# A change to a kernel

A Trainium2 kernel in Tile for eight cores. Each change is traced through the code before it is run; then its result is given, and at the end why.

## The inputs

From the reference program:

~~~python
kernel_name = 'mk_xattn_ffn_d1_seqx_r8_8fce42'
~~~

The reference program's inputs, by name, type and shape, before any split over the cores:

~~~text
x: bfloat16 [16, 128, 128]
ctx_1024: bfloat16 [16, 120, 128]
L0_xattn_Wq_c: bfloat16 [128, 128]
L0_xattn_bq_c: bfloat16 [128]
L0_xattn_Wk_s: bfloat16 [128, 128]
L0_xattn_bk_s: bfloat16 [128]
L0_xattn_Wv_s: bfloat16 [128, 128]
L0_xattn_bv_s: bfloat16 [128]
L0_xattn_Wq_s: bfloat16 [128, 128]
L0_xattn_bq_s: bfloat16 [128]
L0_xattn_Wk_c: bfloat16 [128, 128]
L0_xattn_bk_c: bfloat16 [128]
L0_xattn_Wv_c: bfloat16 [128, 128]
L0_xattn_bv_c: bfloat16 [128]
L0_xattn_Wg: bfloat16 [128, 256]
L0_xattn_bg: bfloat16 [128]
L0_ffn_gate_w: bfloat16 [128, 16]
L0_ffn_gate_b: bfloat16 [16]
L0_ffn_shared_wg: bfloat16 [128, 64]
L0_ffn_shared_wu: bfloat16 [128, 64]
L0_ffn_shared_wd: bfloat16 [64, 128]
L0_ffn_experts_wg: bfloat16 [16, 128, 64]
L0_ffn_experts_wu: bfloat16 [16, 128, 64]
L0_ffn_experts_wd: bfloat16 [16, 64, 128]
~~~

## The kernel

This version passes the check below. Parts that the changes do not touch are left out, as marked.

~~~python
import numpy as np
import ml_dtypes
from concourse import mybir, bass
from concourse.libnrt import PhysicalAddress, logical_to_physical_core_id, get_dma_mask_from_physical
ACT = mybir.ActivationFunctionType
ALU = mybir.AluOpType
AX = mybir.AxisListType
BF = mybir.dt.bfloat16
F32 = mybir.dt.float32
P = 128
L = 128
KC = 120
SC = float(1.0 / np.sqrt(128.0))
# ... lines 14 to 16 left out
def _interp_T():
    pos = (np.arange(L, dtype=np.float32) + 0.5) * np.float32(KC / L) - np.float32(0.5)
    pos = np.clip(pos, 0.0, KC - 1)
    lo = np.floor(pos).astype(np.int64)
    hi = np.minimum(lo + 1, KC - 1)
# ... lines 22 to 27 left out
def kernel(tc, ins, outs):
    nc = tc.nc
    V, S, T, G = nc.vector, nc.scalar, nc.tensor, nc.gpsimd
# ... lines 31 to 35 left out
    with tc.sbuf_pool(name="sb", bufs=1) as sb, tc.psum_pool(name="ps", bufs=1) as pp, \
            tc.manual_schedule(engines={ET.PE, ET.Activation, ET.DVE, ET.Pool, ET.SP}):
        PB = [pp.tile([P, 512], F32, tag=f"ps{i}", name=f"bank{i}") for i in range(8)]
        def st(shape, dt, name):
            return sb.tile(shape, dt, name=name)
        W, B = {}, {}
# ... lines 42 to 44 left out
        It = st([P, P], BF, "I")
        I = It[:]
        V.memset(It[:], 1.0)
        G.affine_select(out=It[:], in_=It[:], compare_op=ALU.is_equal, fill=0.0, base=0, pattern=[[-1, P]], channel_multiplier=1)
# ... lines 49 to 51 left out
        load(nc.sync, "X", ins["x"][:, :, :].rearrange("b l d -> l b d"), [P, 2, P], ld)
        load(nc.scalar, "C", ins["ctx_1024"][:, :, :].rearrange("b l d -> l b d"), [KC, 2, P], ld)
        X, C = [ld["X"][:, b, :] for b in range(2)], ld["C"]
        S.preload_act_table_set("exp_and_others")
        load(nc.gpsimd, "Wq_s", g("Wq_s")[:, :], [P, P], W)
        load(nc.gpsimd, "Wq_c", g("Wq_c")[:, :], [P, P], W)
        load(nc.gpsimd, "Wg", g("Wg")[:, :], [P, 256], W)
        load(nc.gpsimd, "Wv_c", g("Wv_c")[:, :], [P, P], W)
        load(nc.sync, "Wk_c", g("Wk_c")[:, :], [P, P], W)
        load(nc.sync, "bq_s", g("bq_s")[:].unsqueeze(1), [P, 1], B)
        load(nc.sync, "Wk_s", g("Wk_s")[:, :], [P, P], W)
        load(nc.sync, "bq_c", g("bq_c")[:].unsqueeze(1), [P, 1], B)
        load(nc.sync, "Wv_s", g("Wv_s")[:, :], [P, P], W)
        load(nc.sync, "MT", mt_d[0:KC, :], [KC, P], ld)
        load(nc.sync, "bv_c", g("bv_c")[:].unsqueeze(1), [P, 1], B)
        load(nc.sync, "bv_s", g("bv_s")[:].unsqueeze(1), [P, 1], B)
        load(nc.sync, "bg", g("bg")[:].unsqueeze(1), [P, 1], B)
        load(nc.sync, "WEG", f("experts_wg")[:, :, :].rearrange("e d i -> d e i"), [P, 16, 64], ld)
        load(nc.sync, "WEU", f("experts_wu")[:, :, :].rearrange("e d i -> d e i"), [P, 16, 64], ld)
        load(nc.sync, "GW", f("gate_w")[:, :], [P, 16], ld)
        load(nc.sync, "GB", f("gate_b")[:].unsqueeze(0), [1, 16], ld)
        load(nc.sync, "WSG", f("shared_wg")[:, :], [P, 64], ld)
        load(nc.sync, "WSU", f("shared_wu")[:, :], [P, 64], ld)
        load(nc.sync, "WED", f("experts_wd")[:, :, :].rearrange("e (i j) d -> (e i) j d", j=8), [P, 8, P], ld)
        ld["WSD"] = st([P, P], BF, "WSD")
        for b in range(2):
            nc.sync.dma_start(out=ld["WSD"][64 * b:64 * b + 64, :], in_=f("shared_wd")[:, :])
        MT, GW, GB, WSG, WSU, WSD, WED = (ld[k] for k in ("MT", "GW", "GB", "WSG", "WSU", "WSD", "WED"))
        wgf = ld["WEG"][:].rearrange("d e i -> d (e i)").rearrange("d (p j) -> d j p", j=8)
        wuf = ld["WEU"][:].rearrange("d e i -> d (e i)").rearrange("d (p j) -> d j p", j=8)
        mhalf = st([P, 1], F32, "mhalf")
        G.memset(mhalf[:], -0.5)
        stt = {}
        for n in range(2):
            for b in range(2):
                s = stt[n, b] = st([P, 9], F32, f"st{n}{b}")
                V.memset(s[:, 6:8], 0.0)
                V.memset(s[:, 8:9], 128.0 * 1e-5)
        ones = st([1, P], BF, "ones")
        V.memset(ones[:], 1.0)
        R = st([P, 5, P], BF, "R")
        V.tensor_scalar(R[:, 0, :], I, -1.0, None, op0=ALU.mult)
        V.tensor_copy(R[:, 2, :], I)
        V.tensor_copy(R[:, 3, :], I)
        IP = st([P, P], BF, "IP")
        V.tensor_copy(IP[:].rearrange("p (t h) -> p t h", t=2), I.rearrange("p (h t) -> p t h", t=2))
        mvs, rss = {}, {}
        def bn(n, b, src):
            V.bn_stats(stt[n, b][:, 0:6], src)
        def aggr(n, b):
            mvs[n, b] = st([P, 2], F32, f"mv{n}{b}")
            V.bn_aggr(mvs[n, b][:], stt[n, b][:])
        for n in range(2):
            for b in range(2):
                rss[n, b] = st([P, 1], F32, f"rs{n}{b}")
        def power(n, b):
            G.tensor_tensor(rss[n, b][:], mvs[n, b][:, 1:2], mhalf[:], op=ALU.pow)
        def ln_apply(n, b, dst, src):
            V.tensor_scalar(dst, src, mvs[n, b][:, 0:1], rss[n, b][:], op0=ALU.subtract, op1=ALU.mult)
        XN = [st([P, P], BF, f"XN{b}") for b in range(2)]
        XT = [st([P, P], BF, f"XT{b}") for b in range(2)]
        CT = st([P, 2, KC], BF, "CT")
        A = [st([P, P], BF, f"A{k}") for k in range(2)]
        U = st([P, 2], BF, "U")
        G1 = st([P, 2, KC], BF, "G1")
        G2 = st([P, 2, KC], BF, "G2")
        RV1 = st([P, 2, P], BF, "RV1")
        RV2 = st([P, 2, P], BF, "RV2")
        NM1, NM2 = ([st([n, 1], F32, f"nm{k}{b}") for b in range(2)] for k, n in ((1, P), (2, KC)))
        Z1, Z2 = ([st([n, 1], F32, f"z{k}{b}") for b in range(2)] for k, n in ((1, P), (2, KC)))
        E1, E2 = ([st([n, P + KC - n], BF, f"E{k}{b}") for b in range(2)] for k, n in ((1, P), (2, KC)))
        M1, M2 = ([st([n, P], BF, f"M{k}{b}") for b in range(2)] for k, n in ((1, P), (2, KC)))
        T1, T2 = ([st([n, P], BF, f"T{k}{b}") for b in range(2)] for k, n in ((1, KC), (2, P)))
        VV1, VV2 = ([st([n, 2, P], BF, f"VV{k}{b}") for b in range(2)] for k, n in ((1, KC), (2, P)))
        TH, GD, X1 = ([st([P, P], F32, f"{n}{b}") for b in range(2)] for n in ("TH", "GD", "X1"))
        XC, DG, XB, XHT, WB = ([st([P, P], BF, f"{n}{b}") for b in range(2)] for n in ("XC", "DG", "XB", "XHT", "WB"))
        th, wt = ([st([P, 16], F32, f"{n}{b}") for b in range(2)] for n in ("th", "wt"))
        m8 = [st([P, 8], F32, f"m8{b}") for b in range(2)]
        den = [st([P, 1], F32, f"den{b}") for b in range(2)]
        wn = [st([P, 16, 8], BF, f"wn{b}") for b in range(2)]
        bh = [(b, h) for b in range(2) for h in range(2)]
        sl, hub, hm, H = ({k: st([P, 4, P], BF, f"{n}{k[0]}{k[1]}") for k in bh} for n in ("sl", "hub", "hm", "H"))
        HS, ss = st([P, P], BF, "HS"), st([P, P], BF, "ss")
        O = [st([P, P], BF, f"O{b}") for b in range(2)]
        every = [st([64, 8, 2 * P], BF, f"every{b}") for b in range(2)]
# ... lines 137 to 304 stand in the diff
            T.matmul(up001[:, 3, :], wgf[:, 7, :], XHT[0][:], start=True, stop=True)
            up101 = PB[6][0:P, 0:4 * P].rearrange("p (a q) -> p a q", a=4)
            T.matmul(up101[:, 0, :], wuf[:, 4, :], XHT[0][:], start=True, stop=True)
# ... lines 308 to 406 stand in the diff
            for arm in tc.SwitchCoreId([mybir.EngineType.Pool, mybir.EngineType.SP], n=128):
                rank = arm.logical % 8
                phys = [logical_to_physical_core_id(arm.logical - rank + r, arm.node_id_4, trn_type="TRN2") for r in range(8)]
                masks = [get_dma_mask_from_physical(p, phys[0]) for p in phys]
                pa = PhysicalAddress.from_phys(phys[0])
                for b in range(2):
                    for t in range(2):
                        cc.remote_dma(every[b][:, rank, P * t:P * t + P], O[b][64 * t:64 * t + 64, :], remote_sem=cc.sems[b], pid=pa.pnc, routing_id=pa.rid, dma_engine_mask=masks[rank])
                if rank == 0:
                    for b in range(2):
                        cc.wait_inc(cc.sems[b], 2 * sum(bin(m).count("1") for m in masks), acquire=[every[b][:]])
                        for q in range(0, 64, 32):
                            nc.sync.dma_start(out=out[:, :, :].rearrange("(r b) (h t) d -> b h r (t d)", b=2, t=2)[b, q:q + 32], in_=every[b][q:q + 32])
~~~

## The check

Each version is built for the chip and then run in the instruction-level simulator with its race detector on. The run must end, and the outputs must be finite and agree with the reference within bounds. A version can fail by a data race, a semaphore race, a deadlock, NaN or inf, wrong values, a read of memory that it has not written, or a refusal by the build. The simulator fills memory that was never written with NaN and refuses most reads of bytes that still belong to an earlier tile. Tile gives a tile its slot at its first write; tiles of one tag take their slots in the order in which the code first writes them, while other ready work may be reordered; a deadlock over slots is found when the kernel is built.

## Change 1, to the kernel above

~~~diff
--- before.py
+++ after.py
@@ -137,168 +137,159 @@
         def fill(z, n, cols=128):
             for _ in range(n):
                 T.matmul(z[:, 0:cols], I, FZ[:, 0:cols], start=True, stop=True)
-        bn(0, 0, X[0][:])
         fz = PB[0][:]
         fill(fz, 5, 512)
         cu = PB[1][0:P, 0:2 * KC].rearrange("p (a q) -> p a q", a=2)
         T.matmul(cu[:, 0, :], C[:, 0, :], I[0:KC, 0:KC], start=True, stop=True)
         T.matmul(cu[:, 1, :], C[:, 1, :], I[0:KC, 0:KC], start=True, stop=True)
         S.copy(CT[:], cu)
+        bn(0, 0, X[0][:])
+        aggr(0, 0)
+        bn(0, 1, X[1][:])
+        aggr(0, 1)
         u = PB[2][0:P, 0:2]
         T.matmul(u[:, 1:2], W["Wk_c"][:], B["bq_s"][:], start=True, stop=True)
         a2 = PB[3][0:P, 0:P]
         T.matmul(a2, W["Wq_s"][:], W["Wk_c"][:], start=True, stop=True)
+        power(0, 0)
+        S.mul(U[:, 1:2], u[:, 1:2], SC)
         S.mul(A[1][:], a2, SC)
-        S.mul(U[:, 1:2], u[:, 1:2], SC)
         a1 = PB[4][0:P, 0:P]
         T.matmul(a1, W["Wk_s"][:], W["Wq_c"][:], start=True, stop=True)
-        aggr(0, 0)
-        power(0, 0)
-        bn(0, 1, X[1][:])
-        S.mul(A[0][:], a1, SC)
-        aggr(0, 1)
         ln_apply(0, 0, XN[0][:], X[0][:])
         xt0 = PB[5][0:P, 0:P]
         T.matmul(xt0, XN[0][:], I, start=True, stop=True)
-        power(0, 1)
-        S.copy(XT[0][:], xt0)
+        V.tensor_copy(XT[0][:], xt0)
         g20 = PB[6][0:P, 0:KC]
         T.matmul(g20, A[1][:], CT[:, 0, :], start=True, stop=True)
         T.matmul(u[:, 0:1], W["Wk_s"][:], B["bq_c"][:], start=True, stop=True)
-        ln_apply(0, 1, XN[1][:], X[1][:])
+        S.mul(U[:, 0:1], u[:, 0:1], SC)
+        S.mul(A[0][:], a1, SC)
         wgt = PB[7][0:P, 0:2 * P].rearrange("p (a q) -> p a q", a=2)
         T.matmul(wgt[:, 0, :], W["Wg"][:, 0:P], I, start=True, stop=True)
         T.matmul(wgt[:, 1, :], W["Wg"][:, P:256], I, start=True, stop=True)
         g10 = PB[1][0:P, 0:KC]
         T.matmul(g10, A[0][:], CT[:, 0, :], start=True, stop=True)
-        V.tensor_copy(G1[:, 0, :], g10)
         S.copy(G2[:, 0, :], g20)
-        S.mul(U[:, 0:1], u[:, 0:1], SC)
         g11 = PB[3][0:P, 0:KC]
         T.matmul(g11, A[0][:], CT[:, 1, :], start=True, stop=True)
-        S.copy(R[:, 1:5:3, :], wgt)
         g21 = PB[4][0:P, 0:KC]
         T.matmul(g21, A[1][:], CT[:, 1, :], start=True, stop=True)
+        s20 = PB[2][0:KC, 0:P]
+        T.matmul(s20, U[:, 1:2].to_broadcast([P, KC]), XT[0][:], start=True, stop=False)
+        T.matmul(s20, G2[:, 0, :], XT[0][:], start=False, stop=True)
+        power(0, 1)
+        ln_apply(0, 1, XN[1][:], X[1][:])
+        S.copy(R[:, 1:5:3, :], wgt)
+        V.tensor_copy(G1[:, 0, :], g10)
         V.tensor_copy(G2[:, 1, :], g21)
-        s20 = PB[5][0:KC, 0:P]
-        T.matmul(s20, G2[:, 0, :], XT[0][:], start=True, stop=False)
         S.copy(G1[:, 1, :], g11)
-        T.matmul(s20, U[:, 1:2].to_broadcast([P, KC]), XT[0][:], start=False, stop=True)
+        s10 = PB[5][0:P, 0:KC]
+        T.matmul(s10, U[:, 0:1].to_broadcast([P, P]), CT[:, 0, :], start=True, stop=False)
         xt1 = PB[6][0:P, 0:P]
         T.matmul(xt1, XN[1][:], I, start=True, stop=True)
-        s10 = PB[2][0:P, 0:KC]
-        T.matmul(s10, XT[0][:], G1[:, 0, :], start=True, stop=False)
-        T.matmul(s10, U[:, 0:1].to_broadcast([P, P]), CT[:, 0, :], start=False, stop=True)
+        T.matmul(s10, XT[0][:], G1[:, 0, :], start=False, stop=True)
         V.tensor_reduce(NM2[0][:], s20, axis=AX.X, op=ALU.max, negate=True)
+        V.tensor_reduce(NM1[0][:], s10, axis=AX.X, op=ALU.max, negate=True)
+        rv2 = PB[7][0:P, 0:2 * P].rearrange("p (a q) -> p a q", a=2)
+        T.matmul(rv2, W["Wv_c"][:], R[:, 3:5, :], start=True, stop=True)
+        V.tensor_copy(RV2[:], rv2)
+        S.copy(XT[1][:], xt1)
+        s11 = PB[1][0:P, 0:KC]
+        T.matmul(s11, U[:, 0:1].to_broadcast([P, P]), CT[:, 1, :], start=True, stop=False)
+        S.activation(E2[0][:], s20, ACT.Exp, bias=NM2[0][:], accum_out=Z2[0][:])
+        rv1 = PB[3][0:P, 0:2 * P].rearrange("p (a q) -> p a q", a=2)
+        T.matmul(rv1, W["Wv_s"][:], R[:, 0:2, :], start=True, stop=True)
+        s21 = PB[4][0:KC, 0:P]
+        T.matmul(s21, U[:, 1:2].to_broadcast([P, KC]), XT[1][:], start=True, stop=False)
+        S.activation(E1[0][:], s10, ACT.Exp, bias=NM1[0][:], accum_out=Z1[0][:])
+        S.copy(RV1[:], rv1)
+        T.matmul(s11, XT[1][:], G1[:, 1, :], start=False, stop=True)
+        V.reciprocal(Z2[0][:], Z2[0][:])
+        T.matmul(s21, G2[:, 1, :], XT[1][:], start=False, stop=True)
+        v20 = PB[6][0:P, 0:2 * P].rearrange("p (a q) -> p a q", a=2)
+        T.matmul(v20, XT[0][:], RV2[:], start=True, stop=True)
+        V.tensor_reduce(NM2[1][:], s21, axis=AX.X, op=ALU.max, negate=True)
+        S.activation(E2[1][:], s21, ACT.Exp, bias=NM2[1][:], accum_out=Z2[1][:])
         with tc.collective(replica_groups=[list(range(8))], shared_outs=[every[0][:], every[1][:]], sems=2) as cc:
-            V.tensor_reduce(NM1[0][:], s10, axis=AX.X, op=ALU.max, negate=True)
-            S.copy(XT[1][:], xt1)
-            rv2 = PB[1][0:P, 0:2 * P].rearrange("p (a q) -> p a q", a=2)
-            T.matmul(rv2, W["Wv_c"][:], R[:, 3:5, :], start=True, stop=True)
-            V.tensor_copy(RV2[:], rv2)
-            rv1 = PB[7][0:P, 0:2 * P].rearrange("p (a q) -> p a q", a=2)
-            T.matmul(rv1, W["Wv_s"][:], R[:, 0:2, :], start=True, stop=True)
-            S.activation(E2[0][:], s20, ACT.Exp, bias=NM2[0][:], accum_out=Z2[0][:])
-            S.activation(E1[0][:], s10, ACT.Exp, bias=NM1[0][:], accum_out=Z1[0][:])
-            fill(fz, 2)
-            s11 = PB[3][0:P, 0:KC]
-            T.matmul(s11, XT[1][:], G1[:, 1, :], start=True, stop=False)
-            s21 = PB[4][0:KC, 0:P]
-            T.matmul(s21, G2[:, 1, :], XT[1][:], start=True, stop=False)
-            V.reciprocal(Z2[0][:], Z2[0][:])
-            T.matmul(s21, U[:, 1:2].to_broadcast([P, KC]), XT[1][:], start=False, stop=True)
-            V.tensor_reduce(NM2[1][:], s21, axis=AX.X, op=ALU.max, negate=True)
-            T.matmul(s11, U[:, 0:1].to_broadcast([P, P]), CT[:, 1, :], start=False, stop=True)
-            S.copy(RV1[:], rv1)
-            v20 = PB[6][0:P, 0:2 * P].rearrange("p (a q) -> p a q", a=2)
-            T.matmul(v20, XT[0][:], RV2[:], start=True, stop=True)
-            F0 = PB[5][0:P, 0:3 * P].rearrange("p (a q) -> p a q", a=3)
+            V.reciprocal(Z1[0][:], Z1[0][:])
+            V.tensor_reduce(NM1[1][:], s11, axis=AX.X, op=ALU.max, negate=True)
+            V.tensor_copy(VV2[0][:], v20)
+            G.tensor_tensor(M2[0][:], MT[:], Z2[0][:].to_broadcast([KC, P]), op=ALU.mult)
+            F0 = PB[2][0:P, 0:3 * P].rearrange("p (a q) -> p a q", a=3)
             T.matmul(F0, B["bv_c"][:].to_broadcast([P, P]), R[:, 2:5, :], start=True, stop=True)
             T.matmul(F0[:, 0:3:2, :], B["bv_s"][:].to_broadcast([P, P]), R[:, 0:2, :], start=False, stop=False, skip_group_check=True)
             T.matmul(F0[:, 2, :], B["bg"][:].to_broadcast([P, P]), I, start=False, stop=False, skip_group_check=True)
             T.matmul(F0[:, 1, :], I, X[0][:], start=False, stop=False, skip_group_check=True)
-            V.reciprocal(Z1[0][:], Z1[0][:])
-            G.tensor_tensor(M2[0][:], MT[:], Z2[0][:].to_broadcast([KC, P]), op=ALU.mult)
-            V.tensor_reduce(NM1[1][:], s11, axis=AX.X, op=ALU.max, negate=True)
-            V.tensor_copy(VV2[0][:], v20)
+            v10 = PB[7][0:KC, 0:2 * P].rearrange("p (a q) -> p a q", a=2)
+            T.matmul(v10, CT[:, 0, :], RV1[:], start=True, stop=True)
+            t20 = PB[5][0:P, 0:P]
+            T.matmul(t20, E2[0][:], M2[0][:], start=True, stop=True)
             G.tensor_tensor(M1[0][:], I, Z1[0][:].to_broadcast([P, P]), op=ALU.mult)
-            S.activation(E2[1][:], s21, ACT.Exp, bias=NM2[1][:], accum_out=Z2[1][:])
             V.reciprocal(Z2[1][:], Z2[1][:])
-            v10 = PB[1][0:KC, 0:2 * P].rearrange("p (a q) -> p a q", a=2)
-            T.matmul(v10, CT[:, 0, :], RV1[:], start=True, stop=True)
-            S.copy(VV1[0][:], v10)
-            t20 = PB[2][0:P, 0:P]
-            T.matmul(t20, E2[0][:], M2[0][:], start=True, stop=True)
-            v21 = PB[7][0:P, 0:2 * P].rearrange("p (a q) -> p a q", a=2)
+            V.tensor_copy(T2[0][:], t20)
+            v21 = PB[3][0:P, 0:2 * P].rearrange("p (a q) -> p a q", a=2)
             T.matmul(v21, XT[1][:], RV2[:], start=True, stop=True)
             t10 = PB[4][0:KC, 0:P]
             T.matmul(t10, E1[0][:], M1[0][:], start=True, stop=True)
-            G.tensor_tensor(M2[1][:], MT[:], Z2[1][:].to_broadcast([KC, P]), op=ALU.mult)
+            fill(fz, 2)
+            V.tensor_copy(T1[0][:], t10)
+            S.copy(VV1[0][:], v10)
+            S.activation(E1[1][:], s11, ACT.Exp, bias=NM1[1][:], accum_out=Z1[1][:])
+            fill(fz, 2)
             v11 = PB[6][0:KC, 0:2 * P].rearrange("p (a q) -> p a q", a=2)
             T.matmul(v11, CT[:, 1, :], RV1[:], start=True, stop=True)
-            S.activation(E1[1][:], s11, ACT.Exp, bias=NM1[1][:], accum_out=Z1[1][:])
-            V.tensor_copy(T2[0][:], t20)
-            V.tensor_copy(T1[0][:], t10)
-            S.copy(VV2[1][:], v21)
             T.matmul(F0[:, 2, :], T2[0][:], VV2[0][:, 1, :], start=False, stop=False, skip_group_check=True)
             T.matmul(F0[:, 0:2, :], T2[0][:], VV2[0][:, 0, :].unsqueeze(1).to_broadcast([P, 2, P]), start=False, stop=False, skip_group_check=True)
+            S.copy(VV2[1][:], v21)
             T.matmul(F0[:, 0:3:2, :], T1[0][:], VV1[0][:], start=False, stop=False, skip_group_check=True)
-            t21 = PB[2][0:P, 0:P]
+            S.activation(TH[0][:], F0[:, 2, :], ACT.Tanh, scale=0.5)
+            S.copy(VV1[1][:], v11)
+            G.tensor_tensor(M2[1][:], MT[:], Z2[1][:].to_broadcast([KC, P]), op=ALU.mult)
+            t21 = PB[5][0:P, 0:P]
             T.matmul(t21, E2[1][:], M2[1][:], start=True, stop=True)
-            V.reciprocal(Z1[1][:], Z1[1][:])
-            F1 = PB[1][0:P, 0:3 * P].rearrange("p (a q) -> p a q", a=3)
+            F1 = PB[7][0:P, 0:3 * P].rearrange("p (a q) -> p a q", a=3)
             T.matmul(F1, B["bv_c"][:].to_broadcast([P, P]), R[:, 2:5, :], start=True, stop=True)
             T.matmul(F1[:, 0:3:2, :], B["bv_s"][:].to_broadcast([P, P]), R[:, 0:2, :], start=False, stop=False, skip_group_check=True)
             T.matmul(F1[:, 2, :], B["bg"][:].to_broadcast([P, P]), I, start=False, stop=False, skip_group_check=True)
             T.matmul(F1[:, 1, :], I, X[1][:], start=False, stop=False, skip_group_check=True)
+            V.reciprocal(Z1[1][:], Z1[1][:])
             V.tensor_scalar(M1[1][:], I, Z1[1][:], None, op0=ALU.mult)
-            S.activation(TH[0][:], F0[:, 2, :], ACT.Tanh, scale=0.5)
+            t11 = PB[4][0:KC, 0:P]
+            T.matmul(t11, E1[1][:], M1[1][:], start=True, stop=True)
             V.tensor_copy(T2[1][:], t21)
             V.scalar_tensor_tensor(GD[0][:], TH[0][:], 1.0, F0[:, 0, :], op0=ALU.add, op1=ALU.mult)
-            t11 = PB[4][0:KC, 0:P]
-            T.matmul(t11, E1[1][:], M1[1][:], start=True, stop=True)
-            V.scalar_tensor_tensor(X1[0][:], GD[0][:], -0.5, F0[:, 1, :], op0=ALU.mult, op1=ALU.add)
-            bn(1, 0, X1[0][:])
-            S.copy(VV1[1][:], v11)
-            fill(fz, 2)
-            aggr(1, 0)
             T.matmul(F1[:, 2, :], T2[1][:], VV2[1][:, 1, :], start=False, stop=False, skip_group_check=True)
             T.matmul(F1[:, 0:2, :], T2[1][:], VV2[1][:, 0, :].unsqueeze(1).to_broadcast([P, 2, P]), start=False, stop=False, skip_group_check=True)
             S.copy(T1[1][:], t11)
             T.matmul(F1[:, 0:3:2, :], T1[1][:], VV1[1][:], start=False, stop=False, skip_group_check=True)
             S.activation(TH[1][:], F1[:, 2, :], ACT.Tanh, scale=0.5)
-            fy = PB[3][:]
+            V.scalar_tensor_tensor(X1[0][:], GD[0][:], -0.5, F0[:, 1, :], op0=ALU.mult, op1=ALU.add)
+            S.preload_act_table_set("silu_and_others")
+            bn(1, 0, X1[0][:])
+            aggr(1, 0)
+            power(1, 0)
+            fy = PB[1][:]
             fill(fy, 4, 512)
-            power(1, 0)
             V.scalar_tensor_tensor(GD[1][:], TH[1][:], 1.0, F1[:, 0, :], op0=ALU.add, op1=ALU.mult)
-            fill(fz, 2)
+            lg = PB[1][0:P, 0:2 * 16].rearrange("p (a q) -> p a q", a=2)
+            T.matmul(lg, ones[:], GB[:].unsqueeze(1).to_broadcast([1, 2, 16]), start=True, stop=True)
             V.tensor_scalar(XC[0][:], X1[0][:], mvs[1, 0][:, 0:1], None, op0=ALU.subtract)
             V.scalar_tensor_tensor(X1[1][:], GD[1][:], -0.5, F1[:, 1, :], op0=ALU.mult, op1=ALU.add)
-            lg = PB[0][0:P, 0:2 * 16].rearrange("p (a q) -> p a q", a=2)
-            T.matmul(lg, ones[:], GB[:].unsqueeze(1).to_broadcast([1, 2, 16]), start=True, stop=True)
+            fill(fz, 2)
             V.tensor_scalar(DG[0][:], IP[:], rss[1, 0][:], None, op0=ALU.mult)
-            bn(1, 1, X1[1][:])
-            G.tensor_copy(XB[0][:], X1[0][:])
-            aggr(1, 1)
-            V.tensor_scalar(XC[1][:], X1[1][:], mvs[1, 1][:, 0:1], None, op0=ALU.subtract)
+            xh0 = PB[0][0:P, 0:P]
+            T.matmul(xh0, XC[0][:], DG[0][:], start=True, stop=True)
             lh = PB[3][0:P, 0:2 * 16].rearrange("p (a q) -> p a q", a=2)
             T.matmul(lh, ones[:], GB[:].unsqueeze(1).to_broadcast([1, 2, 16]), start=True, stop=True)
-            xh0 = PB[7][0:P, 0:P]
-            T.matmul(xh0, XC[0][:], DG[0][:], start=True, stop=True)
-            V.tensor_copy(XB[1][:], X1[1][:])
-            power(1, 1)
-            S.preload_act_table_set("silu_and_others")
+            bn(1, 1, X1[1][:])
             S.copy(XHT[0][:], xh0)
             T.matmul(lh[:, 0, :], XHT[0][:], GW[:], start=False, stop=True, skip_group_check=True)
+            aggr(1, 1)
+            power(1, 1)
+            V.tensor_copy(XB[1][:], X1[1][:])
             T.matmul(lg[:, 0, :], XHT[0][:], GW[:], start=False, stop=True, skip_group_check=True)
-            S.activation(th[0][:], lh[:, 0, :], ACT.Tanh, scale=0.5)
-            V.max(m8[0][:], lg[:, 0, :])
-            V.tensor_scalar(DG[1][:], IP[:], rss[1, 1][:], None, op0=ALU.mult)
-            G.tensor_scalar(th[0][:], th[0][:], 1.0, None, op0=ALU.add)
-            V.scalar_tensor_tensor(wt[0][:], lg[:, 0, :], m8[0][:, 1:2], th[0][:], op0=ALU.is_ge, op1=ALU.mult, accum_out=den[0][:])
-            V.reciprocal(den[0][:], den[0][:])
-            G.tensor_tensor(wn[0][:], wt[0][:].unsqueeze(2).to_broadcast([P, 16, 8]), den[0][:].unsqueeze(2).to_broadcast([P, 16, 8]), op=ALU.mult)
-            up001 = PB[2][0:P, 0:4 * P].rearrange("p (a q) -> p a q", a=4)
+            up001 = PB[5][0:P, 0:4 * P].rearrange("p (a q) -> p a q", a=4)
             T.matmul(up001[:, 0, :], wgf[:, 4, :], XHT[0][:], start=True, stop=True)
             T.matmul(up001[:, 1, :], wgf[:, 5, :], XHT[0][:], start=True, stop=True)
             T.matmul(up001[:, 2, :], wgf[:, 6, :], XHT[0][:], start=True, stop=True)
@@ -308,99 +299,108 @@
             T.matmul(up101[:, 1, :], wuf[:, 5, :], XHT[0][:], start=True, stop=True)
             T.matmul(up101[:, 2, :], wuf[:, 6, :], XHT[0][:], start=True, stop=True)
             T.matmul(up101[:, 3, :], wuf[:, 7, :], XHT[0][:], start=True, stop=True)
+            V.tensor_scalar(XC[1][:], X1[1][:], mvs[1, 1][:, 0:1], None, op0=ALU.subtract)
+            S.activation(th[0][:], lh[:, 0, :], ACT.Tanh, scale=0.5)
+            S.activation(sl[0, 1][:], up001, ACT.Silu)
+            V.max(m8[0][:], lg[:, 0, :])
+            V.tensor_scalar(DG[1][:], IP[:], rss[1, 1][:], None, op0=ALU.mult)
             xh1 = PB[4][0:P, 0:P]
             T.matmul(xh1, XC[1][:], DG[1][:], start=True, stop=True)
-            S.activation(sl[0, 1][:], up001, ACT.Silu)
-            up000 = PB[5][0:P, 0:4 * P].rearrange("p (a q) -> p a q", a=4)
+            V.tensor_scalar(th[0][:], th[0][:], 1.0, None, op0=ALU.add)
+            V.scalar_tensor_tensor(wt[0][:], lg[:, 0, :], m8[0][:, 1:2], th[0][:], op0=ALU.is_ge, op1=ALU.mult, accum_out=den[0][:])
+            V.reciprocal(den[0][:], den[0][:])
+            up000 = PB[2][0:P, 0:4 * P].rearrange("p (a q) -> p a q", a=4)
             T.matmul(up000[:, 0, :], wgf[:, 0, :], XHT[0][:], start=True, stop=True)
             T.matmul(up000[:, 1, :], wgf[:, 1, :], XHT[0][:], start=True, stop=True)
             T.matmul(up000[:, 2, :], wgf[:, 2, :], XHT[0][:], start=True, stop=True)
             T.matmul(up000[:, 3, :], wgf[:, 3, :], XHT[0][:], start=True, stop=True)
             S.copy(XHT[1][:], xh1)
-            up100 = PB[1][0:P, 0:4 * P].rearrange("p (a q) -> p a q", a=4)
+            G.tensor_copy(XB[0][:], X1[0][:])
+            up100 = PB[7][0:P, 0:4 * P].rearrange("p (a q) -> p a q", a=4)
             T.matmul(up100[:, 0, :], wuf[:, 0, :], XHT[0][:], start=True, stop=True)
             T.matmul(up100[:, 1, :], wuf[:, 1, :], XHT[0][:], start=True, stop=True)
             T.matmul(up100[:, 2, :], wuf[:, 2, :], XHT[0][:], start=True, stop=True)
             T.matmul(up100[:, 3, :], wuf[:, 3, :], XHT[0][:], start=True, stop=True)
             T.matmul(lg[:, 1, :], XHT[1][:], GW[:], start=False, stop=True, skip_group_check=True)
+            S.activation(sl[0, 0][:], up000, ACT.Silu)
+            T.matmul(lh[:, 1, :], XHT[1][:], GW[:], start=False, stop=True, skip_group_check=True)
             V.tensor_tensor(hm[0, 1][:], sl[0, 1][:], up101, op=ALU.mult)
-            V.max(m8[1][:], lg[:, 1, :])
-            T.matmul(lh[:, 1, :], XHT[1][:], GW[:], start=False, stop=True, skip_group_check=True)
-            hs = PB[7][0:P, 0:2 * P].rearrange("p (a q) -> p a q", a=2)
+            S.activation(th[1][:], lh[:, 1, :], ACT.Tanh, scale=0.5)
+            hs = PB[0][0:P, 0:2 * P].rearrange("p (a q) -> p a q", a=2)
             T.matmul(hs[0:64, 0, :], WSG[:], XHT[0][:], start=True, stop=True)
             T.matmul(hs[64:128, 0, :], WSG[:], XHT[1][:], start=True, stop=True)
             T.matmul(hs[0:64, 1, :], WSU[:], XHT[0][:], start=True, stop=True)
             T.matmul(hs[64:128, 1, :], WSU[:], XHT[1][:], start=True, stop=True)
-            S.activation(sl[0, 0][:], up000, ACT.Silu)
-            S.activation(th[1][:], lh[:, 1, :], ACT.Tanh, scale=0.5)
+            G.tensor_tensor(wn[0][:], wt[0][:].unsqueeze(2).to_broadcast([P, 16, 8]), den[0][:].unsqueeze(2).to_broadcast([P, 16, 8]), op=ALU.mult)
+            S.activation(ss[:], hs[:, 0, :], ACT.Silu)
+            V.max(m8[1][:], lg[:, 1, :])
             V.tensor_tensor(hm[0, 0][:], sl[0, 0][:], up100, op=ALU.mult)
-            G.tensor_scalar(th[1][:], th[1][:], 1.0, None, op0=ALU.add)
-            V.scalar_tensor_tensor(wt[1][:], lg[:, 1, :], m8[1][:, 1:2], th[1][:], op0=ALU.is_ge, op1=ALU.mult, accum_out=den[1][:])
-            wb0 = PB[2][0:P, 0:P]
+            wb0 = PB[5][0:P, 0:P]
             T.matmul(wb0, wn[0][:].rearrange("p e i -> p (e i)"), I, start=True, stop=True)
-            S.activation(ss[:], hs[:, 0, :], ACT.Silu)
             up011 = PB[4][0:P, 0:4 * P].rearrange("p (a q) -> p a q", a=4)
             T.matmul(up011[:, 0, :], wgf[:, 4, :], XHT[1][:], start=True, stop=True)
             T.matmul(up011[:, 1, :], wgf[:, 5, :], XHT[1][:], start=True, stop=True)
             T.matmul(up011[:, 2, :], wgf[:, 6, :], XHT[1][:], start=True, stop=True)
             T.matmul(up011[:, 3, :], wgf[:, 7, :], XHT[1][:], start=True, stop=True)
-            up110 = PB[5][0:P, 0:4 * P].rearrange("p (a q) -> p a q", a=4)
+            G.tensor_scalar(th[1][:], th[1][:], 1.0, None, op0=ALU.add)
+            up110 = PB[2][0:P, 0:4 * P].rearrange("p (a q) -> p a q", a=4)
             T.matmul(up110[:, 0, :], wuf[:, 0, :], XHT[1][:], start=True, stop=True)
             T.matmul(up110[:, 1, :], wuf[:, 1, :], XHT[1][:], start=True, stop=True)
             T.matmul(up110[:, 2, :], wuf[:, 2, :], XHT[1][:], start=True, stop=True)
             T.matmul(up110[:, 3, :], wuf[:, 3, :], XHT[1][:], start=True, stop=True)
             S.copy(WB[0][:], wb0)
             S.activation(sl[1, 1][:], up011, ACT.Silu)
-            y0 = PB[3][0:P, 0:P]
-            T.matmul(y0, IP[:], XB[0][:], start=True, stop=False)
-            T.matmul(y0, DG[0][:], XC[0][:], start=False, stop=False)
-            S.copy(hub[1, 0][:], up110)
+            V.scalar_tensor_tensor(wt[1][:], lg[:, 1, :], m8[1][:, 1:2], th[1][:], op0=ALU.is_ge, op1=ALU.mult, accum_out=den[1][:])
             V.tensor_tensor(HS[:], ss[:], hs[:, 1, :], op=ALU.mult)
             G.tensor_tensor(H[0, 1][:, 0:2, :], hm[0, 1][:, 0:2, :], WB[0][:].unsqueeze(1).to_broadcast([P, 2, P]), op=ALU.mult)
             V.reciprocal(den[1][:], den[1][:])
-            G.tensor_tensor(wn[1][:], wt[1][:].unsqueeze(2).to_broadcast([P, 16, 8]), den[1][:].unsqueeze(2).to_broadcast([P, 16, 8]), op=ALU.mult)
-            up010 = PB[6][0:P, 0:4 * P].rearrange("p (a q) -> p a q", a=4)
+            S.copy(hub[1, 0][:], up110)
+            y0 = PB[6][0:P, 0:P]
+            T.matmul(y0, IP[:], XB[0][:], start=True, stop=False)
+            T.matmul(y0, DG[0][:], XC[0][:], start=False, stop=False)
+            V.tensor_tensor(H[0, 0][:], hm[0, 0][:], WB[0][:].unsqueeze(1).to_broadcast([P, 4, P]), op=ALU.mult)
+            up010 = PB[3][0:P, 0:4 * P].rearrange("p (a q) -> p a q", a=4)
             T.matmul(up010[:, 0, :], wgf[:, 0, :], XHT[1][:], start=True, stop=True)
             T.matmul(up010[:, 1, :], wgf[:, 1, :], XHT[1][:], start=True, stop=True)
             T.matmul(up010[:, 2, :], wgf[:, 2, :], XHT[1][:], start=True, stop=True)
             T.matmul(up010[:, 3, :], wgf[:, 3, :], XHT[1][:], start=True, stop=True)
-            S.activation(sl[1, 0][:], up010, ACT.Silu)
-            up111 = PB[2][0:P, 0:4 * P].rearrange("p (a q) -> p a q", a=4)
+            up111 = PB[5][0:P, 0:4 * P].rearrange("p (a q) -> p a q", a=4)
             T.matmul(up111[:, 0, :], wuf[:, 4, :], XHT[1][:], start=True, stop=True)
             T.matmul(up111[:, 1, :], wuf[:, 5, :], XHT[1][:], start=True, stop=True)
             T.matmul(up111[:, 2, :], wuf[:, 6, :], XHT[1][:], start=True, stop=True)
             T.matmul(up111[:, 3, :], wuf[:, 7, :], XHT[1][:], start=True, stop=True)
-            V.tensor_tensor(H[0, 0][:], hm[0, 0][:], WB[0][:].unsqueeze(1).to_broadcast([P, 4, P]), op=ALU.mult)
+            G.tensor_tensor(wn[1][:], wt[1][:].unsqueeze(2).to_broadcast([P, 16, 8]), den[1][:].unsqueeze(2).to_broadcast([P, 16, 8]), op=ALU.mult)
+            T.matmul(y0, HS[0:64, :], WSD[0:64, :], start=False, stop=False)
+            S.activation(sl[1, 0][:], up010, ACT.Silu)
+            T.matmul(y0, H[0, 0][:, 0, :], WED[:, 0, :], start=False, stop=False)
+            T.matmul(y0, H[0, 0][:, 1, :], WED[:, 1, :], start=False, stop=False)
+            wb1 = PB[7][0:P, 0:P]
+            T.matmul(wb1, wn[1][:].rearrange("p e i -> p (e i)"), I, start=True, stop=True)
+            y1 = PB[1][0:P, 0:P]
+            T.matmul(y1, IP[:], XB[1][:], start=True, stop=False)
+            T.matmul(y1, DG[1][:], XC[1][:], start=False, stop=False)
+            V.tensor_tensor(hm[1, 1][:], sl[1, 1][:], up111, op=ALU.mult)
+            G.tensor_tensor(H[0, 1][:, 2:4, :], hm[0, 1][:, 2:4, :], WB[0][:].unsqueeze(1).to_broadcast([P, 2, P]), op=ALU.mult)
+            T.matmul(y0, H[0, 0][:, 2, :], WED[:, 2, :], start=False, stop=False)
+            T.matmul(y0, H[0, 0][:, 3, :], WED[:, 3, :], start=False, stop=False)
             T.matmul(y0, H[0, 1][:, 0, :], WED[:, 4, :], start=False, stop=False)
             T.matmul(y0, H[0, 1][:, 1, :], WED[:, 5, :], start=False, stop=False)
-            wb1 = PB[1][0:P, 0:P]
-            T.matmul(wb1, wn[1][:].rearrange("p e i -> p (e i)"), I, start=True, stop=True)
-            T.matmul(y0, HS[0:64, :], WSD[0:64, :], start=False, stop=False)
-            T.matmul(y0, H[0, 0][:, 2, :], WED[:, 2, :], start=False, stop=False)
-            T.matmul(y0, H[0, 0][:, 3, :], WED[:, 3, :], start=False, stop=False)
-            V.tensor_tensor(hm[1, 1][:], sl[1, 1][:], up111, op=ALU.mult)
-            S.copy(WB[1][:], wb1)
             V.tensor_tensor(hm[1, 0][:], sl[1, 0][:], hub[1, 0][:], op=ALU.mult)
-            T.matmul(y0, H[0, 0][:, 0, :], WED[:, 0, :], start=False, stop=False)
-            T.matmul(y0, H[0, 0][:, 1, :], WED[:, 1, :], start=False, stop=False)
-            V.tensor_tensor(H[1, 1][:, 0:2, :], hm[1, 1][:, 0:2, :], WB[1][:].unsqueeze(1).to_broadcast([P, 2, P]), op=ALU.mult)
-            G.tensor_tensor(H[0, 1][:, 2:4, :], hm[0, 1][:, 2:4, :], WB[0][:].unsqueeze(1).to_broadcast([P, 2, P]), op=ALU.mult)
             T.matmul(y0, H[0, 1][:, 2, :], WED[:, 6, :], start=False, stop=False)
             T.matmul(y0, H[0, 1][:, 3, :], WED[:, 7, :], start=False, stop=True)
+            T.matmul(y1, HS[64:128, :], WSD[64:128, :], start=False, stop=False)
+            S.copy(WB[1][:], wb1)
+            V.tensor_tensor(H[1, 1][:, 0:2, :], hm[1, 1][:, 0:2, :], WB[1][:].unsqueeze(1).to_broadcast([P, 2, P]), op=ALU.mult)
             V.tensor_tensor(H[1, 0][:, 0:2, :], hm[1, 0][:, 0:2, :], WB[1][:].unsqueeze(1).to_broadcast([P, 2, P]), op=ALU.mult)
-            V.tensor_tensor(H[1, 0][:, 2:4, :], hm[1, 0][:, 2:4, :], WB[1][:].unsqueeze(1).to_broadcast([P, 2, P]), op=ALU.mult)
-            y1 = PB[0][0:P, 0:P]
-            T.matmul(y1, IP[:], XB[1][:], start=True, stop=False)
-            T.matmul(y1, DG[1][:], XC[1][:], start=False, stop=False)
-            T.matmul(y1, HS[64:128, :], WSD[64:128, :], start=False, stop=False)
+            S.copy(O[0][:], y0)
             G.tensor_tensor(H[1, 1][:, 2:4, :], hm[1, 1][:, 2:4, :], WB[1][:].unsqueeze(1).to_broadcast([P, 2, P]), op=ALU.mult)
             T.matmul(y1, H[1, 1][:, 0, :], WED[:, 4, :], start=False, stop=False)
             T.matmul(y1, H[1, 1][:, 1, :], WED[:, 5, :], start=False, stop=False)
-            S.copy(O[0][:], y0)
             T.matmul(y1, H[1, 0][:, 0, :], WED[:, 0, :], start=False, stop=False)
             T.matmul(y1, H[1, 0][:, 1, :], WED[:, 1, :], start=False, stop=False)
             T.matmul(y1, H[1, 1][:, 2, :], WED[:, 6, :], start=False, stop=False)
             T.matmul(y1, H[1, 1][:, 3, :], WED[:, 7, :], start=False, stop=False)
+            V.tensor_tensor(H[1, 0][:, 2:4, :], hm[1, 0][:, 2:4, :], WB[1][:].unsqueeze(1).to_broadcast([P, 2, P]), op=ALU.mult)
             T.matmul(y1, H[1, 0][:, 2, :], WED[:, 2, :], start=False, stop=False)
             T.matmul(y1, H[1, 0][:, 3, :], WED[:, 3, :], start=False, stop=True)
             S.copy(O[1][:], y1)
~~~

### Trace

1. Hunk by hunk.
 - Hunk 1, front part: `bn(0, 0, ...)` moves after the CT copy; both `aggr(0, *)` come earlier. `XT[0]` is copied by V instead of S. Score banks change: s20 in PB2, s10 in PB5, s11 in PB1, s21 in PB4, rv2 in PB7, rv1 in PB3. The `U` broadcast matmul becomes the opener of each score group.
 - Hunk 1, collective: `with tc.collective(...)` opens after the E2[1] activation instead of before NM1[0].
 - Hunk 1, middle: F0 PB2, v10 PB7, t20/t21 PB5, v21 PB3, F1 PB7; fy and lg PB1; xh0 PB0; lh stays in PB3; the silu preload moves up; up001 PB5.
 - Hunk 2: `th[0]` add goes from G to V; XB[0] is copied later; up000 PB2, up100 PB7, hs PB0, wb0 PB5, up110 PB2, y0 PB6, up010 PB3, up111 PB5, wb1 PB7, y1 PB1; the y0 products are reordered.

2. Can the new orders deadlock? All five engines are under `tc.manual_schedule`, read here as keeping the written order per queue. Dependencies Tile derives point from earlier to later text. Queues and dependencies then both follow one total order, so local instructions form no cycle. What remains is whether each value is written, and each bank drained, textually before its next use.

3. Early operands. `power(0, 0)` needs `mvs[0, 0]`, set by `aggr(0, 0)` above it; `power(0, 1)` follows `aggr(0, 1)`. `ln_apply(0, 0, ...)` follows the first power, and `ln_apply(0, 1, ...)` directly follows the second. XN[0] → xt0 → `V.tensor_copy(XT[0][:], xt0)` is in order; V may read PSUM and write bf16 to SBUF. `bn` and `aggr` are adjacent on V, and the Trainium skill's VectorE page warns that the DRAIN after every DVE op does not make a same-engine read-after-write safe. These operands are tile accesses, for which Tile generates the waits.

4. PB2: u to s20. u column 1 is read by `S.mul(U[:, 1:2], ...)` before column 0's start=True matmul. Column 0 is read by `S.mul(U[:, 0:1], ...)` before s20 opens. Both columns are therefore consumed.

5. Does the new opener break a score group? s20 opens with `U[:, 1:2]` and XT[0], then adds `G2[:, 0, :]` with start=False. Output is [120,128] both times, so quadrant coverage is identical. G2[:,0] was copied from g20 earlier. s10 opens in PB5 (xt0 already copied), xt1 goes to PB6, and s10 then adds XT[0]·G1[:,0], with G1[:,0] copied above. No start lands in PB5 between. s11 opens in PB1 after `V.tensor_copy(G1[:, 0, :], g10)`; its second half comes after rv1 (PB3) and the s21 opener (PB4). s21 opens after g21 went to G2[:,1] and closes with v20 yet to come in PB6. Each has one start in its bank, so no bits are cleared mid-group.

6. Are scores read only when complete? NM2[0] and NM1[0] follow both halves of s20 and s10. NM2[1] follows `T.matmul(s21, G2[:, 1, :], ...)`, and E2[1] follows NM2[1]. NM1[1] follows the second s11 half, and E1[1] follows NM1[1]. Each reciprocal of Z follows its activation: Z2[0] after E2[0], Z1[0] after E1[0], Z2[1] after E2[1], Z1[1] after E1[1]. M2 and M1 come after the matching reciprocal.

7. Reuse in the attention tail.
 - PB7: wgt is copied into R[:,1:5:3] before rv2; rv2 is copied to RV2 before v10; VV1[0] is copied before F1.
 - PB3: g11 → G1[:,1] before rv1; RV1 before v21; VV2[1] before lh.
 - PB4: NM2[1] and E2[1] precede t10; T1[0] precedes t11; T1[1] precedes xh1.
 - PB5: NM1[0] and E1[0] precede t20; T2[0] precedes t21; T2[1] precedes up001.
 - PB6: g20 copied before xt1, XT[1] before v20, VV2[0] before v11, VV1[1] before up101.
 - PB2: E2[0] and NM2[0] precede F0.

8. F0 and F1. F0 opens over all three planes, reading R[:,2:5], whose plane 4 came from wgt above. Every later part has start=False, and the intervening v10, t20, v21, t10, v11 and fills use PB7, PB5, PB3, PB4, PB6 and PB0. TH[0] reads plane 2 after the T1[0] product. For F1, TH[1] likewise follows T1[1]. GD[0] and X1[0] read F0 before up000 takes PB2; GD[1] and X1[1] read F1 before up100 takes PB7.

9. Suspicion: lg now shares PB1 with fy, whose fills have start=True. `fill(fy, 4, 512)` stands before `T.matmul(lg, ones[:], ...)`, and the later `fill(fz, 2)` goes to PB0. The next start in PB1 is `T.matmul(y1, IP[:], ...)`, after the wt[1] instruction, the last reader of lg. The bits set by the bias matmul therefore survive both `lg[:, 0, :]` and `lg[:, 1, :]` additions. For lh in PB3, the next start is up010, after `S.activation(th[1][:], lh[:, 1, :], ...)`. The gate keeps its logits.

10. The same-bank overlap of T writing `lg[:, 1, :]` while V reads `lg[:, 0, :]` would be a collision under the PSUM page. All are slices of one tile, and Tile serialises same-bank accesses of two engines within a tensor.

11. Activation table. `S.preload_act_table_set("silu_and_others")` now follows `S.activation(TH[1][:], ...)`, the last use before it; no Exp remains. Afterwards come copies, Tanh of th and Silu, the functions that also followed the preload before.

12. MoE operands. XC[0] needs aggr(1,0), and DG[0] needs power(1,0): both above. XC[1] and DG[1] follow aggr(1,1) and power(1,1). The V add on th[0] is SBUF to SBUF and follows the Tanh; wt[0], den[0], wn[0], wb0 and WB[0] then run in order. XB[0] is copied well before y0's IP product; XB[1] before y1's.

13. MoE banks. PB0: the last fz fill precedes xh0, and XHT[0] is copied before hs. PB5: sl[0,1] read before wb0, WB[0] before up111. PB6: hm[0,1] reads up101 before y0. PB2: sl[0,0] before up110, hub[1,0] copied after. PB7: hm[0,0] before wb1. PB4: XHT[1] before up011.

14. y0 sum: XB, XC, HS low half, then H[0,0] planes 0–3 with WED 0–3, H[0,1] planes 0–3 with WED 4–7. That is eight expert products, each once; planes 2:4 of H[0,1] are written by G before use, and stop is on the last. y1: XB, XC, HS high half, H[1,1] 0,1 with WED 4,5, H[1,0] 0,1, H[1,1] 2,3, then H[1,0] 2,3 after its V write. Also eight. O[0] and O[1] follow the stops.

15. Moved collective. Does anything moved out of it touch `every` or `cc.sems`? No: the moved lines touch score tiles only. The `remote_dma` calls and `wait_inc` are unchanged and still inside. Every core runs the same text, so the ready exchange is merely placed later in it.

16. Weighing: no use before a write, no bank overwritten before its reader, no illegal operand. The riskiest new access is lg in PB1 behind the fy fills and ahead of y1. It is closed by the fills standing before the bias matmul and by wt[1] standing before y1. The residual doubt is how the builder handles the later collective entry. The forecast is a pass.

Verdict before the run: it passes the check (chance of passing: 92 in 100).

### Result

The version passed the check.

## Why change 1 passed

A near version read memory that it had not written, or went out of bounds:

~~~text
concourse.bass_interp.WorkerFailure: Worker process crashed during simulation: 1 (exit code 1), 2 (exit code 1), 3 (exit code 1), 4 (exit code 1), 5 (exit code 1), 6 (exit code 1), 7 (exit code 1), 8 (exit code 1)
Worker 1 raised RuntimeError: Attempt to read data for psum tensor bank2_104 (id: 3) accessed memory that's uninitialized
(The other workers' errors are in this exception's `raised`, and on stderr.)
~~~

From that version to this one:

~~~diff
--- before.py
+++ after.py
@@ -161,8 +161,8 @@
         T.matmul(xt0, XN[0][:], I, start=True, stop=True)
         V.tensor_copy(XT[0][:], xt0)
-        S.mul(U[:, 0:1], u[:, 0:1], SC)
         g20 = PB[6][0:P, 0:KC]
         T.matmul(g20, A[1][:], CT[:, 0, :], start=True, stop=True)
         T.matmul(u[:, 0:1], W["Wk_s"][:], B["bq_c"][:], start=True, stop=True)
+        S.mul(U[:, 0:1], u[:, 0:1], SC)
         S.mul(A[0][:], a1, SC)
         wgt = PB[7][0:P, 0:2 * P].rearrange("p (a q) -> p a q", a=2)
~~~

The easiest place to break is the two-column tile `u = PB[2][0:P, 0:2]`. Its columns are written by two separate matmuls and scaled by two separate `S.mul` calls. Column 1 is filled early by `T.matmul(u[:, 1:2], W["Wk_c"][:], ...)`. Column 0 is filled only by `T.matmul(u[:, 0:1], W["Wk_s"][:], B["bq_c"][:], ...)`, which stands after g20. In this version `S.mul(U[:, 0:1], u[:, 0:1], SC)` follows that matmul, so the read finds written PSUM.

The near version differs only in having this `S.mul` before g20 and therefore before the column's only writer. No printed line there had yet written column 0 of PB2. The message, "psum tensor bank2_104 ... uninitialized", names bank 2, where `u` lies. It does not name the instruction, but the moved `S.mul` is the only line that differs between the failing and the passing version, so it is the read that failed. The deciding rule, that reading unwritten memory fails, comes from the stated check and the message. Dependencies run from earlier to later text, so nothing makes a read wait for a writer that comes later.

The remaining new orders hold as well: s20 opens in PB2 after both columns are consumed, and lg's bias matmul in PB1 follows `fill(fy, 4, 512)`, with no further start there until y1, after wt[1].

The trace in hindsight. Step 4 comes nearest: it places both reads before s20 opens, which is true. It never states that column 0's matmul stands before `S.mul(U[:, 0:1], ...)`, and all that it does state would hold for the near version too; only the general claim in step 16, "no use before a write", covers that order, and here it is true. Two details are false but harmless: step 1 lists s21 in PB4 among the changed banks, though s21 was in PB4 before, and step 15 says that the moved lines touch score tiles only, though lines for XT[1], RV1, RV2 and v20 also move out of the collective; none of them touches `every` or `cc.sems`. Step 2 rested on a reading of `tc.manual_schedule` as keeping written order, a guess about the builder, and step 16 left the later collective entry open; the pass settles that doubt for the build and the simulator only. Step 10's collision on a chip is not run.

To carry over. When a change moves scaling copies out of a PSUM tile whose columns are written by separate matmuls, check for each column that its own matmul stands before the copy that reads it.
